# A change to a kernel

A Trainium2 kernel in Tile for eight cores. Each change is traced through the code before it is run; then its result is given, and at the end why.

## The inputs

From the reference program:

~~~python
kernel_name = 'mk_adaln_d1_jaxref_r4_da528c'
~~~

The reference program's inputs, by name, type and shape, before any split over the cores:

~~~text
L0_attn_x: bfloat16 [32, 512, 256]
L0_attn_decay_logit: bfloat16 [256]
L0_attn_W: bfloat16 [256, 256]
L0_attn_b: bfloat16 [256]
L0_attn_conv_w: bfloat16 [256, 1, 5]
L0_attn_conv_b: bfloat16 [256]
L0_ffn_Wp1: bfloat16 [256, 128]
L0_ffn_bp1: bfloat16 [128]
L0_ffn_Wp2: bfloat16 [128, 8]
L0_ffn_bp2: bfloat16 [8]
L0_ffn_W1: bfloat16 [8, 256, 512]
L0_ffn_b1: bfloat16 [8, 512]
L0_ffn_W2: bfloat16 [8, 512, 256]
L0_ffn_b2: bfloat16 [8, 256]
L0_ffn_Wo: bfloat16 [256, 256]
L0_ffn_bo: bfloat16 [256]
L0_c: bfloat16 [32, 256]
L0_wmod: bfloat16 [256, 1536]
~~~

## The kernel

This version passes the check below. Lines that stand in the diff are not repeated here, as marked.

~~~python
from concourse import bass, mybir
from concourse.libnrt import (
    PhysicalAddress,
    get_dma_mask_from_physical,
    logical_to_physical_core_id,
)
from concourse.masks import make_identity
BF = mybir.dt.bfloat16
F32 = mybir.dt.float32
U32 = mybir.dt.uint32
ACT = mybir.ActivationFunctionType
ALU = mybir.AluOpType
ET = mybir.EngineType
ALL8 = ("core_a", "core_b", "hbm")
NB = 4
T = 512
D = 256
E = 8
F = 512
EPS = 1e-5
def input_shard_spec():
    return {
        "L0_attn_x": (ALL8, None, None),
        "L0_c": (ALL8, None),
        "L0_ffn_W2": (ALL8, None, None),
    }
class Kernel:
    def __init__(self, tc, ins, outs, pools):
        self.tc, self.nc, self.ins, self.out = tc, tc.nc, ins, outs[0]
        self.cst, self.wrk, self.sml, self.pst, self.psx, self.psf, self.pso = pools
        self.t = [dict() for _ in range(NB)]
    def loads(self):
        nc, cst, ins = self.nc, self.cst, self.ins
        x = ins["L0_attn_x"]
        self.recv = cst.tile([128, NB, 7, 4, D], BF, name="recv")
# ... lines 36 to 45 stand in the diff
        self.wo = cst.tile([128, 2, D], BF, name="wo")
        self.cw = cst.tile([128, 2, 5], BF, name="cw")
        self.w1 = cst.tile([128, 2, E, F], BF, name="w1")
# ... lines 49 to 167 stand in the diff
                nc.tensor.transpose(pw[:, k, e], self.w[:, e, k * 128:(k + 1) * 128], self.ident[:])
        nc.scalar.activation(self.wT[:], pw[:].rearrange("p k e c -> p k (e c)"), ACT.Copy)
# ... lines 170 to 247 stand in the diff
        nc.gpsimd.memset(h[:, :, 0:2], 0.0)
        nc.gpsimd.memset(h[:, :, T + 2:T + 4], 0.0)
        pts = []
        for k in range(2):
            pt = self.pst.tile([128, 4, 128], BF, name="pt")
            for j in range(4):
                nc.tensor.transpose(pt[:, j], t["z1"][:, j, k * 128:(k + 1) * 128], self.ident[:])
            pts.append(pt)
        for k in range(2):
            nc.scalar.activation(h[:, k, 2:T + 2], pts[k][:].rearrange("p a b -> p (a b)"), ACT.Identity,
                                 bias=self.hbi[:, k, b:b + 1], scale=self.hsc[:, k, b:b + 1])
# ... lines 259 to 274 stand in the diff
                                     self.dg[:, k * 5 + tap],
                                     start=(q == 0 and k == 0 and tap == 0), stop=False,
                                     skip_group_check=True)
    def wmm(self, b, half):
# ... lines 279 to 284 stand in the diff
    def x1(self, b, half):
        nc, t = self.nc, self.t[b]
        if half == 0:
# ... lines 288 to 320 stand in the diff
        pts = []
        for k in range(2):
            pt = self.pst.tile([128, 4, 128], BF, name="pt")
            for j in range(4):
                nc.tensor.transpose(pt[:, j], t["z2"][:, j, k * 128:(k + 1) * 128], self.ident[:])
# ... lines 326 to 332 stand in the diff
        for k in range(2):
            nc.tensor.matmul(pl[:], self.wp1[:, k], t["h2"][:, k, T - 1:T], start=(k == 0), stop=(k == 1))
        t["gl"] = gl = self.sml.tile([128, 1], BF, name="gl")
# ... lines 336 to 358 stand in the diff
    def w2s(self, b):
        nc, t = self.nc, self.t[b]
# ... lines 361 to 404 stand in the diff
            rpa = PhysicalAddress.from_phys(root, node_id=arm.node_id_4)
            me = int(arm) % 128
            for i, (sem, lo, hi) in enumerate(parts):
                if rank == 0:
                    if i == 0:
                        cc.wait_entry_barrier(synchronizes=[recv[:]])
                    total = 0
# ... lines 412 to 425 stand in the diff
        tc.sbuf_pool(name="wrk", bufs=2) as wrk,
        tc.sbuf_pool(name="sml", bufs=4) as sml,
        tc.psum_pool(name="pst", bufs=2) as pst,
        tc.psum_pool(name="psx", bufs=2) as psx,
        tc.psum_pool(name="psf", bufs=2) as psf,
# ... lines 431 to 524 stand in the diff
~~~

## The check

Each version is built for the chip and then run in the instruction-level simulator with its race detector on. The run must end, and the outputs must be finite and agree with the reference within bounds. A version can fail by a data race, a semaphore race, a deadlock, NaN or inf, wrong values, a read of memory that it has not written, or a refusal by the build. The simulator fills memory that was never written with NaN and refuses most reads of bytes that still belong to an earlier tile. Tile gives a tile its slot at its first write; tiles of one tag take their slots in the order in which the code first writes them, while other ready work may be reordered; a deadlock over slots is found when the kernel is built.

## Change 1, to the kernel above

~~~diff
--- before.py
+++ after.py
@@ -36,10 +36,10 @@
         self.w2o_all = cst.tile([128, E, 4, D], BF, name="w2o_all")
         self.w2o_mine = cst.tile([128, 4, D], BF, name="w2o_mine")
         self.x = [cst.tile([128, 4, D], BF, name=f"x{b}") for b in range(NB)]
-        self.xp = [cst.tile([128, 4, D], BF, name=f"xp{b}") for b in range(NB)]
-        self.sma = cst.tile([5, D], BF, name="sma")
-        self.smb = cst.tile([11, D], BF, name="smb")
+        self.sma = cst.tile([7, D], BF, name="sma")
         self.b1r = cst.tile([E, F], BF, name="b1r")
+        self.b2r = cst.tile([E, D], BF, name="b2r")
+        self.bor = cst.tile([E, D], BF, name="bor")
         self.wmod = cst.tile([128, 2, 6 * D], BF, name="wmod")
         self.w = cst.tile([128, 2, D], BF, name="w")
         self.w2 = cst.tile([128, 4, D], BF, name="w2")
@@ -49,119 +49,139 @@
         self.wp1 = cst.tile([128, 2, 128], BF, name="wp1")
         self.wp2 = cst.tile([128, E], BF, name="wp2")
         self.bp1 = cst.tile([128, 1], BF, name="bp1")
-        self.bp2 = cst.tile([128, E], BF, name="bp2")
+        self.bp2 = cst.tile([1, E], BF, name="bp2")
+        self.ident = cst.tile([128, 128], BF, name="ident")
+        self.mhalf = cst.tile([128, 4], F32, name="mhalf")
         def row(ap, n=1):
             return ap.rearrange("(o f) -> o f", o=1).broadcast_to([n, ap.shape[0]])
         def xload(b, lo, hi):
             nc.sync.dma_start(out=self.x[b][:, lo:hi],
                               in_=x[b, lo * 128:hi * 128].rearrange("(j p) c -> p j c", p=128))
-        make_identity_tile = cst.tile([128, 128], BF, name="ident")
-        self.ident = make_identity_tile
+        nc.vector.memset(self.mhalf[:], -0.5)
+        warm = cst.tile([128, 1], F32, name="warm")
+        nc.scalar.activation(warm[:], self.mhalf[:, 0:1], ACT.Gelu)
+        nc.sync.dma_start(out=self.sma[0:NB], in_=ins["L0_c"][:, :])
         xload(0, 0, 2)
-        nc.scalar.dma_start(out=self.sma[0:NB], in_=ins["L0_c"][:, :])
-        nc.scalar.dma_start(out=self.sma[NB:NB + 1], in_=row(ins["L0_attn_decay_logit"]))
+        nc.sync.dma_start(out=self.sma[NB:NB + 1], in_=row(ins["L0_attn_decay_logit"]))
+        xload(0, 2, 4)
         nc.scalar.dma_start(out=self.cw[:], in_=ins["L0_attn_conv_w"].rearrange("(k p) o t -> p k (o t)", p=128))
-        xload(0, 2, 4)
+        make_identity(nc, self.ident[:])
+        nc.gpsimd.dma_start(out=self.sma[5:6], in_=row(ins["L0_attn_b"]))
+        nc.gpsimd.dma_start(out=self.sma[6:7], in_=row(ins["L0_attn_conv_b"]))
         wm = ins["L0_wmod"].rearrange("(k p) n -> p k n", p=128)
         nc.sync.dma_start(out=self.wmod[:, :, 0:3 * D], in_=wm[:, :, 0:3 * D])
+        nc.sync.dma_start(out=self.w[:], in_=ins["L0_attn_W"].rearrange("(k p) n -> p k n", p=128))
         nc.sync.dma_start(out=self.wmod[:, :, 3 * D:], in_=wm[:, :, 3 * D:])
-        nc.sync.dma_start(out=self.w[:], in_=ins["L0_attn_W"].rearrange("(k p) n -> p k n", p=128))
+        xload(1, 0, 4)
         nc.sync.dma_start(out=self.w2[:], in_=ins["L0_ffn_W2"][0].rearrange("(k p) n -> p k n", p=128))
         nc.sync.dma_start(out=self.wo[:], in_=ins["L0_ffn_Wo"].rearrange("(k p) n -> p k n", p=128))
-        xload(1, 0, 4)
-        make_identity(nc, self.ident[:])
-        nc.gpsimd.dma_start(out=self.smb[0:1], in_=row(ins["L0_attn_b"]))
-        nc.gpsimd.dma_start(out=self.smb[1:2], in_=row(ins["L0_attn_conv_b"]))
-        nc.gpsimd.dma_start(out=self.smb[2:3], in_=row(ins["L0_ffn_bo"]))
-        nc.gpsimd.dma_start(out=self.smb[3:11], in_=ins["L0_ffn_b2"][:, :])
         nc.sync.dma_start(out=self.wp1[:], in_=ins["L0_ffn_Wp1"].rearrange("(k p) n -> p k n", p=128))
         nc.sync.dma_start(out=self.wp2[:], in_=ins["L0_ffn_Wp2"][:, :])
         nc.sync.dma_start(out=self.b1r[:], in_=ins["L0_ffn_b1"][:, :])
+        nc.sync.dma_start(out=self.b2r[:], in_=ins["L0_ffn_b2"][:, :])
+        nc.sync.dma_start(out=self.bor[:], in_=row(ins["L0_ffn_bo"], E))
         nc.sync.dma_start(out=self.bp1[:], in_=ins["L0_ffn_bp1"].rearrange("(p o) -> p o", o=1))
-        nc.sync.dma_start(out=self.bp2[:], in_=row(ins["L0_ffn_bp2"], 128))
+        nc.sync.dma_start(out=self.bp2[:], in_=row(ins["L0_ffn_bp2"]))
+        xload(2, 0, 4)
         W1 = ins["L0_ffn_W1"]
         for k in range(2):
             nc.sync.dma_start(out=self.w1[:, k], in_=W1[:, k * 128:(k + 1) * 128, :].rearrange("e p f -> p e f"))
-        xload(2, 0, 4)
         xload(3, 0, 4)
-    def consts(self):
-        nc, cst = self.nc, self.cst
-        self.mhalf = cst.tile([128, 4], F32, name="mhalf")
-        nc.vector.memset(self.mhalf[:], -0.5)
-        warm = cst.tile([128, 1], F32, name="warm")
-        nc.scalar.activation(warm[:], self.mhalf[:, 0:1], ACT.Gelu)
-    def mod_setup(self):
+    def mod_in(self):
         nc, cst = self.nc, self.cst
         pt = self.pst.tile([128, 2, 8], BF, name="pt")
         for k in range(2):
-            nc.tensor.transpose(pt[:, k, 0:5], self.sma[:, k * 128:(k + 1) * 128], self.ident[0:5, 0:5])
-        ct = cst.tile([128, 2, 5], F32, name="ct")
-        th = cst.tile([128, 2, 5], F32, name="th")
+            nc.tensor.transpose(pt[:, k, 0:5], self.sma[0:5, k * 128:(k + 1) * 128], self.ident[0:5, 0:5])
+        self.ct = ct = cst.tile([128, 2, 5], F32, name="ct")
+        self.th = th = cst.tile([128, 2, 5], F32, name="th")
         nc.scalar.activation(th[:], pt[:, :, 0:5], ACT.Tanh, scale=0.5)
-        nc.vector.tensor_copy(ct[:], pt[:, :, 0:5])
-        sg = cst.tile([128, 2, 5], F32, name="sg")
-        nc.vector.tensor_scalar(sg[:], th[:], 0.5, 0.5, ALU.mult, ALU.add)
+        self.a = sg = cst.tile([128, 2, 5], F32, name="sg")
         self.scT = cst.tile([128, 2, NB], BF, name="scT")
-        nc.vector.tensor_tensor(self.scT[:], sg[:, :, 0:NB], ct[:, :, 0:NB], ALU.mult)
-        self.a = sg
         self.oma = cst.tile([128, 2], F32, name="oma")
-        nc.vector.tensor_scalar(self.oma[:], th[:, :, NB], -0.5, 0.5, ALU.mult, ALU.add)
-        psm = self.psf.tile([128, 6, 2, NB], F32, name="pf")
-        for m in (0, 1, 2, 3, 4, 5):
+        return [
+            lambda: nc.vector.tensor_copy(ct[:], pt[:, :, 0:5]),
+            lambda: nc.vector.tensor_scalar(sg[:], th[:], 0.5, 0.5, ALU.mult, ALU.add),
+            lambda: nc.vector.tensor_tensor(self.scT[:], sg[:, :, 0:NB], ct[:, :, 0:NB], ALU.mult),
+            lambda: nc.vector.tensor_scalar(self.oma[:], th[:, :, NB], -0.5, 0.5, ALU.mult, ALU.add),
+        ]
+    def mods(self, g):
+        nc, cst = self.nc, self.cst
+        psm = self.psf.tile([128, 3, 2, NB], F32, name="pf")
+        for i in range(3):
             for blk in range(2):
                 for k in range(2):
-                    nc.tensor.matmul(
-                        psm[:, m, blk], self.wmod[:, k, m * D + blk * 128:m * D + blk * 128 + 128],
-                        self.scT[:, k], start=(k == 0), stop=(k == 1))
-        md = cst.tile([128, 6, 2, NB], F32, name="md")
-        nc.vector.tensor_copy(md[:], psm[:])
-        g3 = md[:, 2:6:3]
-        ab = cst.tile([128, 2, 2, NB], F32, name="ab")
-        s2 = cst.tile([128, 2, 2, NB], F32, name="s2")
-        gg = cst.tile([128, 2, 2, NB], F32, name="gg")
-        for i, m in enumerate((2, 5)):
-            nc.vector.scalar_tensor_tensor(ab[:, i], md[:, m], -1.0, md[:, m], ALU.mult, ALU.max)
-            nc.vector.tensor_scalar(s2[:, i], md[:, m], 0.0, 2.0, ALU.is_ge, ALU.mult)
-        nc.vector.tensor_scalar(ab[:], ab[:], 0.25, None, ALU.max)
-        nc.vector.scalar_tensor_tensor(gg[:], s2[:], -1.0, ab[:], ALU.add, ALU.mult)
-        self.md, self.ga, self.gb = md, gg[:, 0], gg[:, 1]
-        self.hsc = cst.tile([128, 2, NB], F32, name="hsc")
-        self.hbi = cst.tile([128, 2, NB], F32, name="hbi")
-        self.h2sc = cst.tile([128, 2, NB], F32, name="h2sc")
+                    c0 = (3 * g + i) * D + blk * 128
+                    nc.tensor.matmul(psm[:, i, blk], self.wmod[:, k, c0:c0 + 128], self.scT[:, k],
+                                     start=(k == 0), stop=(k == 1))
+        md = cst.tile([128, 3, 2, NB], F32, name=f"md{g}")
+        ab = cst.tile([128, 2, NB], F32, name=f"ab{g}")
+        s2 = cst.tile([128, 2, NB], F32, name=f"s2{g}")
+        gg = cst.tile([128, 2, NB], F32, name=f"gg{g}")
+        sc = cst.tile([128, 2, NB], F32, name=f"sc{g}")
+        bi = cst.tile([128, 2, NB], F32, name=f"bi{g}")
+        v = nc.vector
+        if g == 0:
+            self.ga, self.hsc, self.hbi = gg, sc, bi
+            tail = [
+                lambda: v.scalar_tensor_tensor(sc[:], md[:, 1], 1.0, gg[:], ALU.add, ALU.mult),
+                lambda: v.tensor_tensor(bi[:], md[:, 0], gg[:], ALU.mult),
+            ]
+        else:
+            self.gb, self.h2sc, self.h2bi = gg, sc, md[:, 0]
+            tail = [lambda: v.tensor_scalar(sc[:], md[:, 1], 1.0, None, ALU.add)]
+        return [
+            lambda: v.tensor_copy(md[:], psm[:]),
+            lambda: v.scalar_tensor_tensor(ab[:], md[:, 2], -1.0, md[:, 2], ALU.mult, ALU.max),
+            lambda: v.tensor_scalar(s2[:], md[:, 2], 0.0, 2.0, ALU.is_ge, ALU.mult),
+            lambda: v.tensor_scalar(ab[:], ab[:], 0.25, None, ALU.max),
+            lambda: v.scalar_tensor_tensor(gg[:], s2[:], -1.0, ab[:], ALU.add, ALU.mult),
+        ] + tail
+    def iga_setup(self):
+        nc, cst = self.nc, self.cst
         self.iga = cst.tile([128, 2, NB], F32, name="iga")
-        nc.vector.scalar_tensor_tensor(self.hsc[:], md[:, 1], 1.0, self.ga, ALU.add, ALU.mult)
-        nc.vector.tensor_tensor(self.hbi[:], md[:, 0], self.ga, ALU.mult)
-    def mod_setup2(self):
-        nc, cst = self.nc, self.cst
-        md = self.md
-        nc.vector.reciprocal(self.iga[:], self.ga)
-        nc.vector.tensor_tensor(self.iga[:], self.iga[:], self.oma[:].unsqueeze(2).broadcast_to([128, 2, NB]), ALU.mult)
-        nc.vector.tensor_scalar(self.h2sc[:], md[:, 4], 1.0, None, ALU.add)
-        self.rowv = cst.tile([128, 3, 2, NB], BF, name="rowv")
-        nc.vector.tensor_copy(self.rowv[:, 0], self.ga)
-        nc.vector.tensor_scalar(self.rowv[:, 1], self.gb, 0.3, None, ALU.mult)
-        pt = self.pst.tile([128, 2, 12], BF, name="pt")
-        for k in range(2):
-            nc.tensor.transpose(pt[:, k, 0:11], self.smb[:, k * 128:(k + 1) * 128], self.ident[0:11, 0:11])
-        self.sbT = cst.tile([128, 2, 11], F32, name="sbT")
-        nc.vector.tensor_copy(self.sbT[:], pt[:, :, 0:11])
-        bs = cst.tile([128, 2], F32, name="bs")
-        nc.vector.tensor_tensor(bs[:], self.sbT[:, :, 0], self.sbT[:, :, 1], ALU.add)
-        nc.vector.tensor_tensor(self.rowv[:, 2], self.ga, bs[:].unsqueeze(2).broadcast_to([128, 2, NB]), ALU.mult)
-    def rows(self, b):
+        self.rowv = cst.tile([128, 2, 2, NB], BF, name="rowv")
+        return [
+            lambda: nc.vector.reciprocal(self.iga[:], self.ga[:]),
+            lambda: nc.vector.tensor_copy(self.rowv[:, 0], self.ga[:]),
+            lambda: nc.vector.tensor_tensor(self.iga[:], self.iga[:],
+                                            self.oma[:].unsqueeze(2).broadcast_to([128, 2, NB]), ALU.mult),
+        ]
+    def attn_bias(self):
+        nc, cst = self.nc, self.cst
+        pt = self.pst.tile([128, 2, 8], BF, name="pt")
+        for k in range(2):
+            nc.tensor.transpose(pt[:, k, 0:7], self.sma[:, k * 128:(k + 1) * 128], self.ident[0:7, 0:7])
+        bs = cst.tile([128, 2, 2], F32, name="bs")
+        bt = cst.tile([128, 2], F32, name="bt")
+        gbc = cst.tile([128, 2, NB], BF, name="gbc")
+        nc.vector.tensor_copy(bs[:], pt[:, :, 5:7])
+        nc.vector.tensor_tensor(bt[:], bs[:, :, 0], bs[:, :, 1], ALU.add)
+        nc.vector.tensor_tensor(gbc[:], self.ga[:], bt[:].unsqueeze(2).broadcast_to([128, 2, NB]), ALU.mult)
+        pr = self.pst.tile([NB, 2, 128], BF, name="pt")
+        for k in range(2):
+            nc.tensor.transpose(pr[:, k], gbc[:, k], self.ident[:])
+        self.abias = cst.tile([NB, D], BF, name="abias")
+        nc.vector.tensor_copy(self.abias[:], pr[:].rearrange("p k c -> p (k c)"))
+    def onehots(self):
+        nc, cst = self.nc, self.cst
+        self.oneh = cst.tile([E, E, 128], BF, name="oneh")
+        nc.gpsimd.tensor_copy(self.oneh[:], self.ident[0:E, 0:E].unsqueeze(2).broadcast_to([E, E, 128]))
+    def rows(self, v):
         nc = self.nc
-        self.t[b]["rbc"] = r = self.cst.tile([128, 3, D], BF, name=f"rbc{b}")
-        for lo, hi in ((0, 2), (2, 3)):
+        r = self.cst.tile([128, NB, D], BF, name=f"rbc{v}")
+        for h in range(2):
             ps = self.psf.tile([128, 2, D], F32, name="pf")
-            for v in range(lo, hi):
+            for q in range(2):
                 for k in range(2):
-                    nc.tensor.matmul(ps[:, v - lo, k * 128:(k + 1) * 128],
+                    b = 2 * h + q
+                    nc.tensor.matmul(ps[:, q, k * 128:(k + 1) * 128],
                                      self.rowv[:, v, k, b:b + 1].broadcast_to([128, 128]), self.ident[:],
                                      start=True, stop=True)
-            nc.scalar.activation(r[:, lo:hi], ps[:, 0:hi - lo], ACT.Copy)
+            nc.scalar.activation(r[:, 2 * h:2 * h + 2], ps[:], ACT.Copy)
+        return r
     def wt_setup(self):
         nc, cst = self.nc, self.cst
-        self.wT = cst.tile([128, 2, D], F32, name="wT")
+        self.wT = cst.tile([128, 2, D], BF, name="wT")
         pw = self.pst.tile([128, 2, 2, 128], BF, name="pt")
         for k in range(2):
             for e in range(2):
@@ -170,78 +190,80 @@
     def dg_setup(self):
         nc, cst = self.nc, self.cst
         self.dg = cst.tile([128, 10, 128], BF, name="dg")
-        nc.gpsimd.tensor_tensor(
-            self.dg[:], self.ident[:].unsqueeze(1).broadcast_to([128, 10, 128]),
-            self.cw[:].rearrange("p k t -> p (k t)").unsqueeze(2).broadcast_to([128, 10, 128]), ALU.mult)
+        cwf = cst.tile([128, 10], F32, name="cwf")
+        nc.gpsimd.tensor_copy(cwf[:], self.cw[:].rearrange("p k t -> p (k t)"))
+        for i in range(5):
+            nc.scalar.activation(self.dg[:, i], self.ident[:], ACT.Copy, scale=cwf[:, i:i + 1])
+        return [lambda i=i: nc.vector.tensor_scalar(self.dg[:, i], self.ident[:], cwf[:, i:i + 1], None, ALU.mult)
+                for i in range(5, 10)]
     def wga(self, b):
         nc = self.nc
-        t = self.t[b]
-        t["wga"] = wg = self.wrk.tile([128, 2, D], BF, name="wga")
-        for k in range(2):
-            nc.vector.scalar_tensor_tensor(wg[:, k], self.wT[:, k], self.iga[:, k, b:b + 1], t["rbc"][:, 0],
-                                           ALU.mult, ALU.mult)
-    def xprime(self, b):
-        self.nc.gpsimd.tensor_tensor(
-            self.xp[b][:], self.x[b][:], self.t[b]["rbc"][:, 2:3].broadcast_to([128, 4, D]), ALU.add)
-    def fold(self):
-        nc, cst = self.nc, self.cst
-        w2T = cst.tile([128, 2, F], BF, name="w2T")
+        wt = self.cst.tile([128, 2, D], F32, name=f"wgt{b}", tag="wgt")
+        self.t[b]["wga"] = wg = self.cst.tile([128, 2, D], BF, name=f"wga{b}")
+        nc.gpsimd.tensor_tensor(wt[:], self.wT[:], self.iga[:, :, b:b + 1].broadcast_to([128, 2, D]), ALU.mult)
+        nc.gpsimd.tensor_tensor(wg[:], wt[:], self.rga[:, b:b + 1, :].broadcast_to([128, 2, D]), ALU.mult)
+    def dgb_setup(self):
+        nc = self.nc
+        self.dgb = self.cst.tile([128, NB, 2, 128], BF, name="dgb")
+        nc.gpsimd.tensor_tensor(
+            self.dgb[:].rearrange("p b k c -> p (b k) c"),
+            self.ident[:].unsqueeze(1).broadcast_to([128, NB * 2, 128]),
+            self.gbT[:].rearrange("p b k -> p (b k)").unsqueeze(2).broadcast_to([128, NB * 2, 128]), ALU.mult)
+    def fold_t(self):
+        nc, cst = self.nc, self.cst
+        self.w2T = w2T = cst.tile([128, 2, F], BF, name="w2T")
         for k in range(2):
             pw = self.pst.tile([128, 4, 128], BF, name="pt")
             for m in range(4):
                 nc.tensor.transpose(pw[:, m], self.w2[:, m, k * 128:(k + 1) * 128], self.ident[:])
             nc.scalar.activation(w2T[:, k], pw[:].rearrange("p a b -> p (a b)"), ACT.Copy)
+    def fold_m(self):
+        nc = self.nc
         for h in range(2):
             pw = self.pso.tile([128, 2, D], F32, name="po")
             for q in range(2):
                 m = 2 * h + q
                 for k in range(2):
-                    nc.tensor.matmul(pw[:, q], w2T[:, k, m * 128:(m + 1) * 128], self.wo[:, k],
+                    nc.tensor.matmul(pw[:, q], self.w2T[:, k, m * 128:(m + 1) * 128], self.wo[:, k],
                                      start=(k == 0), stop=(k == 1))
             nc.scalar.activation(self.w2o_mine[:, 2 * h:2 * h + 2], pw[:], ACT.Copy)
     def bias_setup(self):
         nc, cst = self.nc, self.cst
-        self.seltab = cst.tile([128, 6, E], F32, name="seltab")
-        pb = self.pst.tile([128, 4, E], BF, name="pt")
+        pb = self.pst.tile([128, 6, E], BF, name="pt")
         for m in range(4):
             nc.tensor.transpose(pb[:, m], self.b1r[:, m * 128:(m + 1) * 128], self.ident[0:E, 0:E])
-        nc.vector.tensor_copy(self.seltab[:, 0:4], pb[:])
+        for k in range(2):
+            nc.tensor.transpose(pb[:, 4 + k], self.b2r[:, k * 128:(k + 1) * 128], self.ident[0:E, 0:E])
+        self.b1T = cst.tile([128, 4, E], F32, name="b1T")
+        nc.vector.tensor_copy(self.b1T[:], pb[:, 0:4])
         b2T = cst.tile([128, 2, E], BF, name="b2T")
-        nc.vector.tensor_copy(b2T[:], self.sbT[:, :, 3:11])
-        pd = self.pso.tile([128, 2, E], F32, name="po")
-        for o in range(2):
-            for k in range(2):
-                nc.tensor.matmul(pd[:, o], self.wo[:, k, o * 128:(o + 1) * 128], b2T[:, k],
-                                 start=(k == 0), stop=(k == 1))
-        for o in range(2):
-            nc.vector.tensor_scalar(self.seltab[:, 4 + o], pd[:, o], self.sbT[:, o, 2:3], 0.3, ALU.add, ALU.mult)
+        nc.vector.tensor_copy(b2T[:], pb[:, 4:6])
+        pd = self.pso.tile([E, D], F32, name="po")
+        for k in range(2):
+            nc.tensor.matmul(pd[:], b2T[:, k], self.wo[:, k], start=(k == 0), stop=(k == 1))
+        dl = cst.tile([E, D], BF, name="dl")
+        nc.vector.tensor_tensor(dl[:], pd[:], self.bor[:], ALU.add)
+        self.dlg = cst.tile([E, NB, D], BF, name="dlg")
+        nc.vector.tensor_tensor(self.dlg[:], self.rgb[0:E], dl[:].unsqueeze(1).broadcast_to([E, NB, D]), ALU.mult)
         self.bp1f = cst.tile([128, 1], F32, name="bp1f")
         nc.vector.tensor_copy(self.bp1f[:], self.bp1[:])
-        self.bp2f = cst.tile([128, E], F32, name="bp2f")
-        nc.vector.tensor_copy(self.bp2f[:], self.bp2[:])
-        self.iota = cst.tile([128, E], F32, name="iota")
-        for e in range(E):
-            nc.vector.memset(self.iota[:, e:e + 1], float(e))
-    def ln1_stats(self, b, js=range(4)):
-        nc, t = self.nc, self.t[b]
-        if "mv1" not in t:
-            t["st1"] = self.sml.tile([128, 4, 6], F32, name="st1")
-            t["mv1"] = self.sml.tile([128, 4, 2], F32, name="mv1")
-            t["ve1"] = self.sml.tile([128, 4], F32, name="ve1")
-            t["rs1"] = self.sml.tile([128, 4], F32, name="rs1")
-        for j in js:
-            nc.vector.bn_stats(t["st1"][:, j], self.x[b][:, j])
-            nc.vector.bn_aggr(t["mv1"][:, j], t["st1"][:, j])
-        lo, hi = js[0], js[-1] + 1
-        nc.vector.tensor_scalar(t["ve1"][:, lo:hi], t["mv1"][:, lo:hi, 1], EPS, None, ALU.add)
-        nc.gpsimd.tensor_tensor(t["rs1"][:, lo:hi], t["ve1"][:, lo:hi], self.mhalf[:, lo:hi], ALU.pow)
-    def z1(self, b, js=range(4)):
-        nc, t = self.nc, self.t[b]
-        if "z1" not in t:
-            t["z1"] = self.wrk.tile([128, 4, D], BF, name="z1")
-        for j in js:
-            nc.vector.tensor_scalar(t["z1"][:, j], self.x[b][:, j], t["mv1"][:, j, 0:1], t["rs1"][:, j:j + 1],
-                                    ALU.subtract, ALU.mult)
+    def ln1_stats(self, b):
+        nc, t = self.nc, self.t[b]
+        st = self.sml.tile([128, 4, 6], F32, name="st1")
+        t["mv1"] = mv = self.sml.tile([128, 4, 2], F32, name="mv1")
+        ve = self.sml.tile([128, 4], F32, name="ve1")
+        t["rs1"] = rs = self.sml.tile([128, 4], F32, name="rs1")
+        def last():
+            nc.vector.tensor_scalar(ve[:], mv[:, :, 1], EPS, None, ALU.add)
+            nc.gpsimd.tensor_tensor(rs[:], ve[:], self.mhalf[:], ALU.pow)
+        return ([lambda j=j: nc.vector.bn_stats(st[:, j], self.x[b][:, j]) for j in range(4)]
+                + [lambda j=j: nc.vector.bn_aggr(mv[:, j], st[:, j]) for j in range(4)] + [last])
+    def z1(self, b):
+        nc, t = self.nc, self.t[b]
+        t["z1"] = z = self.wrk.tile([128, 4, D], BF, name="z1")
+        return [lambda j=j: nc.vector.tensor_scalar(z[:, j], self.x[b][:, j], t["mv1"][:, j, 0:1],
+                                                    t["rs1"][:, j:j + 1], ALU.subtract, ALU.mult)
+                for j in range(4)]
     def tr1(self, b):
         nc, t = self.nc, self.t[b]
         t["h"] = h = self.wrk.tile([128, 2, T + 4], BF, name="h")
@@ -259,16 +281,16 @@
     def scan(self, b):
         nc, t = self.nc, self.t[b]
         t["s"] = s = self.wrk.tile([128, 2, T], BF, name="s")
-        for k in range(2):
-            nc.vector.tensor_tensor_scan(s[:, k], self.a[:, k, NB:NB + 1].broadcast_to([128, T]),
-                                         t["h"][:, k, 2:T + 2], 0.0, ALU.mult, ALU.add)
+        return [lambda k=k: nc.vector.tensor_tensor_scan(
+            s[:, k], self.a[:, k, NB:NB + 1].broadcast_to([128, T]), t["h"][:, k, 2:T + 2], 0.0, ALU.mult, ALU.add)
+            for k in range(2)]
     def conv(self, b, half):
         nc, t = self.nc, self.t[b]
         px = self.psx.tile([128, 2, D], F32, name="px")
         t[f"px{half}"] = px
-        for q in range(2):
-            j = 2 * half + q
-            for k in range(2):
+        for k in range(2):
+            for q in range(2):
+                j = 2 * half + q
                 for tap in range(5):
                     nc.tensor.matmul(px[:, q, k * 128:(k + 1) * 128],
                                      t["h"][:, k, j * 128 + tap:j * 128 + tap + 128],
@@ -279,6 +301,8 @@
         nc, t = self.nc, self.t[b]
         for q in range(2):
             j = 2 * half + q
+            nc.tensor.matmul(t[f"px{half}"][:, q], self.oneh[0:NB, b, :], self.abias[:],
+                             start=False, stop=False, skip_group_check=True)
             for k in range(2):
                 nc.tensor.matmul(t[f"px{half}"][:, q], t["s"][:, k, j * 128:(j + 1) * 128], t["wga"][:, k],
                                  start=False, stop=(k == 1), skip_group_check=True)
@@ -288,33 +312,33 @@
             t["x1"] = self.wrk.tile([128, 4, D], BF, name="x1")
             t["sm2"] = self.sml.tile([128, 4], F32, name="sm2")
             t["sq2"] = self.sml.tile([128, 4], F32, name="sq2")
-        for q in range(2):
-            j = 2 * half + q
-            nc.vector.scalar_tensor_tensor(t["x1"][:, j], t[f"px{half}"][:, q], 1.0, self.xp[b][:, j],
+        def one(j, q):
+            nc.vector.scalar_tensor_tensor(t["x1"][:, j], t[f"px{half}"][:, q], 1.0, self.x[b][:, j],
                                            ALU.mult, ALU.add, accum_out=t["sm2"][:, j:j + 1])
-    def sq(self, b, half):
-        nc, t = self.nc, self.t[b]
-        for q in range(2):
-            j = 2 * half + q
             scr = self.wrk.tile([128, D], BF, name="scr")
             nc.scalar.activation(scr[:], t["x1"][:, j], ACT.Square, accum_out=t["sq2"][:, j:j + 1])
+        return [lambda q=q: one(2 * half + q, q) for q in range(2)]
     def ln2(self, b):
         nc, t = self.nc, self.t[b]
         t["mu2"] = mu = self.sml.tile([128, 4], F32, name="mu2")
         m2 = self.sml.tile([128, 4], F32, name="m2")
         ve = self.sml.tile([128, 4], F32, name="ve2")
         t["rs2"] = rs = self.sml.tile([128, 4], F32, name="rs2")
-        nc.vector.tensor_scalar(mu[:], t["sm2"][:], 1.0 / D, None, ALU.mult)
-        nc.vector.tensor_tensor(m2[:], mu[:], mu[:], ALU.mult)
-        nc.vector.scalar_tensor_tensor(ve[:], t["sq2"][:], 1.0 / D, m2[:], ALU.mult, ALU.subtract)
-        nc.vector.tensor_scalar(ve[:], ve[:], 0.0, EPS, ALU.max, ALU.add)
-        nc.gpsimd.tensor_tensor(rs[:], ve[:], self.mhalf[:], ALU.pow)
+        def last():
+            nc.vector.tensor_scalar(ve[:], ve[:], 0.0, EPS, ALU.max, ALU.add)
+            nc.gpsimd.tensor_tensor(rs[:], ve[:], self.mhalf[:], ALU.pow)
+        return [
+            lambda: nc.vector.tensor_scalar(mu[:], t["sm2"][:], 1.0 / D, None, ALU.mult),
+            lambda: nc.vector.tensor_tensor(m2[:], mu[:], mu[:], ALU.mult),
+            lambda: nc.vector.scalar_tensor_tensor(ve[:], t["sq2"][:], 1.0 / D, m2[:], ALU.mult, ALU.subtract),
+            last,
+        ]
     def z2(self, b):
         nc, t = self.nc, self.t[b]
         t["z2"] = z = self.wrk.tile([128, 4, D], BF, name="z2")
-        for j in range(4):
-            nc.vector.tensor_scalar(z[:, j], t["x1"][:, j], t["mu2"][:, j:j + 1], t["rs2"][:, j:j + 1],
-                                    ALU.subtract, ALU.mult)
+        return [lambda j=j: nc.vector.tensor_scalar(z[:, j], t["x1"][:, j], t["mu2"][:, j:j + 1],
+                                                    t["rs2"][:, j:j + 1], ALU.subtract, ALU.mult)
+                for j in range(4)]
     def tr2(self, b):
         nc, t = self.nc, self.t[b]
         t["h2"] = h2 = self.wrk.tile([128, 2, T], BF, name="h2")
@@ -326,7 +350,7 @@
             pts.append(pt)
         for k in range(2):
             nc.scalar.activation(h2[:, k], pts[k][:].rearrange("p a b -> p (a b)"), ACT.Identity,
-                                 bias=self.md[:, 3, k, b:b + 1], scale=self.h2sc[:, k, b:b + 1])
+                                 bias=self.h2bi[:, k, b:b + 1], scale=self.h2sc[:, k, b:b + 1])
     def r1(self, b):
         nc, t = self.nc, self.t[b]
         pl = self.pso.tile([128, 1], F32, name="po")
@@ -336,23 +360,16 @@
         nc.scalar.activation(gl[:], pl[:], ACT.Gelu, bias=self.bp1f[:])
     def r2(self, b):
         nc, t = self.nc, self.t[b]
-        pg = self.pso.tile([128, E], F32, name="po")
-        nc.tensor.matmul(pg[:], t["gl"][:].broadcast_to([128, 128]), self.wp2[:], start=True, stop=True)
-        lg = self.sml.tile([128, E], F32, name="lg")
-        nc.vector.tensor_tensor(lg[:], pg[:], self.bp2f[:], ALU.add)
-        mx = self.sml.tile([128, 8], F32, name="mx")
-        t["ix"] = ix = self.sml.tile([128, 8], U32, name="ix")
-        nc.vector.max_with_indices(mx[:], ix[:], lg[:])
-        ixf = self.sml.tile([128, 1], F32, name="ixf")
-        nc.vector.tensor_copy(ixf[:], ix[:, 0:1])
-        oh = self.sml.tile([128, E], F32, name="oh")
-        nc.vector.tensor_scalar(oh[:], self.iota[:], ixf[:], None, ALU.is_equal)
-        pr = self.sml.tile([128, 6, E], F32, name="pr")
-        nc.vector.tensor_tensor(pr[:], self.seltab[:], oh[:].unsqueeze(1).broadcast_to([128, 6, E]), ALU.mult)
-        t["sel"] = sel = self.sml.tile([128, 6], F32, name="sel")
-        nc.vector.tensor_reduce(sel[:], pr[:], mybir.AxisListType.X, ALU.add)
-        t["rbi"] = rbi = self.sml.tile([128, 2], F32, name="rbi")
-        nc.vector.tensor_tensor(rbi[:], sel[:, 4:6], self.gb[:, :, b], ALU.mult)
+        pg = self.pso.tile([1, E], F32, name="po")
+        nc.tensor.matmul(pg[:], t["gl"][:], self.wp2[:], start=True, stop=True)
+        lg = self.sml.tile([1, E], F32, name="lg")
+        mx = self.sml.tile([1, 8], F32, name="mx")
+        t["ix"] = ix = self.sml.tile([1, 8], U32, name="ix")
+        return [
+            lambda: nc.vector.tensor_tensor(lg[:], pg[:], self.bp2[:], ALU.add),
+            lambda: nc.vector.max(mx[:], lg[:]),
+            lambda: nc.vector.max_index(ix[:], mx[:], lg[:]),
+        ]
     def load_sel(self, b, engine):
         return self.nc.values_load(self.t[b]["ix"][0:1, 0:1], engines=[engine], min_val=0, max_val=E - 1,
                                    skip_runtime_bounds_check_because="argmax over 8 experts")
@@ -361,44 +378,43 @@
         sel = self.load_sel(b, ET.Pool)
         t["w2s"] = w = self.wrk.tile([128, 4, D], BF, name="w2s")
         nc.gpsimd.tensor_tensor(w[:].unsqueeze(1), self.w2o_all[:, bass.ds(sel, 1)],
-                                t["rbc"][:, 1:2].unsqueeze(1).broadcast_to([128, 1, 4, D]), ALU.mult)
-    def res(self, b, k):
-        nc, t = self.nc, self.t[b]
-        if k == 0:
-            t["rT"] = self.wrk.tile([128, 2, T], BF, name="rT")
-        nc.scalar.activation(t["rT"][:, k], t["h2"][:, k], ACT.Identity,
-                             bias=t["rbi"][:, k:k + 1], scale=self.gb[:, k, b:b + 1])
-    def ffn1(self, b):
-        nc, t = self.nc, self.t[b]
-        sel = self.load_sel(b, ET.PE)
-        t["h3"] = h3 = self.wrk.tile([128, 4, T], BF, name="h3")
-        for m in range(4):
+                                self.rgb[:, b:b + 1].unsqueeze(1).broadcast_to([128, 1, 4, D]), ALU.mult)
+    def ffn1(self, b, ms=range(4)):
+        nc, t = self.nc, self.t[b]
+        if "sel" not in t:
+            t["sel"] = self.load_sel(b, ET.PE)
+            t["sela"] = self.load_sel(b, ET.Activation)
+            t["h3"] = self.wrk.tile([128, 4, T], BF, name="h3")
+        sel, sela, h3 = t["sel"], t["sela"], t["h3"]
+        for m in ms:
             pf = self.psf.tile([128, T], F32, name="pf")
             for k in range(2):
                 nc.tensor.matmul(pf[:], self.w1[:, k, bass.ds(sel, 1), m * 128:(m + 1) * 128],
                                  t["h2"][:, k], start=(k == 0), stop=(k == 1))
-            if m == 0:
-                self.res(b, 0)
-            nc.scalar.activation(h3[:, m], pf[:], ACT.Gelu, bias=t["sel"][:, m:m + 1])
-        self.res(b, 1)
-    def ffn2(self, b, half):
+            nc.scalar.activation(h3[:, m], pf[:], ACT.Gelu, bias=self.b1T[:, m, bass.ds(sela, 1)])
+    def ffn2(self, b, half, fine=False):
         nc, t = self.nc, self.t[b]
         if half == 0:
             t["x2"] = self.wrk.tile([128, 4, D], BF, name="x2")
         po = self.pso.tile([128, 2, D], F32, name="po")
         for q in range(2):
             j = 2 * half + q
+            for k in range(2):
+                nc.tensor.matmul(po[:, q, k * 128:(k + 1) * 128], t["h2"][:, k, j * 128:(j + 1) * 128],
+                                 self.dgb[:, b, k], start=(q == 0 and k == 0), stop=False, skip_group_check=True)
+            nc.tensor.matmul(po[:, q], self.oneh[:, bass.ds(t["sel"], 1), :], self.dlg[:, b],
+                             start=False, stop=False, skip_group_check=True)
             for m in range(4):
                 nc.tensor.matmul(po[:, q], t["h3"][:, m, j * 128:(j + 1) * 128], t["w2s"][:, m],
-                                 start=(q == 0 and m == 0), stop=False, skip_group_check=True)
-            for k in range(2):
-                nc.tensor.matmul(po[:, q, k * 128:(k + 1) * 128], t["rT"][:, k, j * 128:(j + 1) * 128],
-                                 self.ident[:], start=False, stop=(k == 1), skip_group_check=True)
-        nc.vector.tensor_tensor(t["x2"][:, 2 * half:2 * half + 2], po[:], t["x1"][:, 2 * half:2 * half + 2], ALU.add)
+                                 start=False, stop=(m == 3), skip_group_check=True)
+        def add(lo, hi):
+            nc.vector.tensor_tensor(t["x2"][:, 2 * half + lo:2 * half + hi], po[:, lo:hi],
+                                    t["x1"][:, 2 * half + lo:2 * half + hi], ALU.add)
+        return [lambda: add(0, 1), lambda: add(1, 2)] if fine else [lambda: add(0, 2)]
     def send(self, b, parts):
         tc, nc, cc, out, recv = self.tc, self.nc, self.cc, self.out, self.recv
         x2 = self.t[b]["x2"]
-        ov = out.rearrange("n (j p) c -> n p j c", p=128)
+        ov = out.rearrange("(r n) (j p) c -> n p r j c", n=NB, p=128)
         for arm in tc.SwitchCoreId([ET.Pool, ET.SP], n=512):
             rank = arm.logical % 8
             root = logical_to_physical_core_id(arm.logical - rank, arm.node_id_4, trn_type="TRN2")
@@ -412,14 +428,20 @@
                     for r in range(1, 8):
                         ph = logical_to_physical_core_id(arm.logical + r, arm.node_id_4, trn_type="TRN2")
                         total += bin(get_dma_mask_from_physical(ph, root)).count("1")
-                    nc.sync.dma_start(out=ov[b, :, lo:hi], in_=x2[:, lo:hi])
+                    nc.sync.dma_start(out=ov[b, :, 0, lo:hi], in_=x2[:, lo:hi])
                     cc.wait_inc(sem, total, acquire=[recv[:, b, :, lo:hi]])
-                    for r in range(1, 8):
-                        nc.sync.dma_start(out=ov[r * NB + b, :, lo:hi], in_=recv[:, b, r - 1, lo:hi])
+                    for j in range(lo, hi):
+                        nc.sync.dma_start(out=ov[b, :, 1:8, j], in_=recv[:, b, :, j])
                 else:
                     cc.remote_dma(recv[:, b, rank - 1, lo:hi], x2[:, lo:hi], remote_sem=sem,
                                   pid=rpa.pnc, routing_id=rpa.rid,
                                   dma_engine_mask=get_dma_mask_from_physical(me, root))
+def run(*seqs):
+    seqs = [list(s) for s in seqs]
+    while any(seqs):
+        for s in seqs:
+            if s:
+                s.pop(0)()
 def kernel(tc, ins, outs):
     with (
         tc.sbuf_pool(name="cst", bufs=1) as cst,
@@ -431,94 +453,120 @@
         tc.psum_pool(name="pso", bufs=2) as pso,
     ):
         K = Kernel(tc, ins, outs, (cst, wrk, sml, pst, psx, psf, pso))
+        K.recv = None
         with tc.manual_schedule():
             K.loads()
-            K.consts()
-            K.dg_setup()
-            K.ln1_stats(0, range(0, 2))
-            K.ln1_stats(0, range(2, 4))
-            K.mod_setup()
-            K.z1(0)
-            K.tr1(0)
-            K.mod_setup2()
-            K.fold()
-            K.wt_setup()
-            K.rows(0)
-            K.wga(0)
-            K.scan(0)
-            K.xprime(0)
-        with tc.collective(
-            replica_groups=[list(range(8))], shared_outs=[K.w2o_all[:], K.recv[:]], sems=2 + NB
-        ) as cc:
-            K.cc = cc
-            sems = cc.sems
-            with tc.manual_schedule():
-                inc = cc.remote_dma_broadcast_einops(
-                    K.w2o_all[:].rearrange("p r m o -> p r (m o)"),
-                    K.w2o_mine[:].rearrange("p m o -> p (m o)"),
-                    remote_sem=sems[0], repeat="R p f -> S p R f")
-                K.conv(0, 0)
-                K.conv(0, 1)
-                K.ln1_stats(1)
-                K.z1(1)
-                K.wmm(0, 0)
-                K.x1(0, 0)
-                K.sq(0, 0)
-                K.wmm(0, 1)
-                K.x1(0, 1)
-                K.sq(0, 1)
-                K.tr1(1)
-                K.rows(1)
-                K.bias_setup()
-                K.xprime(1)
-                K.ln2(0)
-                K.wga(1)
-                K.scan(1)
-                K.z2(0)
-                K.conv(1, 0)
-                K.conv(1, 1)
-                K.ln1_stats(2)
-                K.z1(2)
-                K.tr1(2)
-                K.rows(2)
-                K.xprime(2)
-                cc.wait_inc(sems[0], inc, acquire=[K.w2o_all[:]])
-                for i in range(NB):
-                    K.tr2(i)
-                    if i + 1 < NB:
-                        K.wmm(i + 1, 0)
-                        K.wmm(i + 1, 1)
-                    K.r1(i)
-                    if i + 1 < NB:
-                        K.x1(i + 1, 0)
-                        K.sq(i + 1, 0)
-                        K.x1(i + 1, 1)
-                        K.sq(i + 1, 1)
-                    if i + 2 < NB:
-                        K.conv(i + 2, 0)
-                    K.r2(i)
-                    if i + 2 < NB:
-                        K.conv(i + 2, 1)
-                    if i + 3 < NB:
-                        K.ln1_stats(i + 3)
-                        K.z1(i + 3)
+            body(K, tc)
+    return None
+def body(K, tc):
+    nc = K.nc
+    with tc.collective(
+        replica_groups=[list(range(8))], shared_outs=[K.w2o_all[:], K.recv[:]], sems=3 + NB
+    ) as cc:
+        K.cc = cc
+        sems = cc.sems
+        min_ = K.mod_in()
+        st0 = K.ln1_stats(0)
+        dg = K.dg_setup()
+        run(st0[0:2])
+        run(min_, st0[2:4])
+        run(st0[4:])
+        run(dg)
+        m0 = K.mods(0)
+        run(m0, K.z1(0))
+        K.wt_setup()
+        K.tr1(0)
+        K.conv(0, 0)
+        m1 = K.mods(1)
+        run(K.iga_setup(), m1)
+        K.gbT = cst_gb(K)
+        K.rga = K.rows(0)
+        K.onehots()
+        K.wga(0)
+        K.attn_bias()
+        run(K.scan(0), [])
+        K.conv(0, 1)
+        st1 = K.ln1_stats(1)
+        run(st1)
+        K.fold_t()
+        K.fold_m()
+        run(K.z1(1))
+        inc = cc.remote_dma_broadcast_einops(
+            K.w2o_all[:].rearrange("p r m o -> p r (m o)"),
+            K.w2o_mine[:].rearrange("p m o -> p (m o)"),
+            remote_sem=sems[0], repeat="R p f -> S p R f")
+        K.wmm(0, 0)
+        K.wmm(0, 1)
+        K.tr1(1)
+        run(K.x1(0, 0))
+        run(K.x1(0, 1))
+        K.rgb = K.rows(1)
+        K.wga(1)
+        K.conv(1, 0)
+        K.conv(1, 1)
+        st2 = K.ln1_stats(2)
+        run(st2, K.ln2(0))
+        K.bias_setup()
+        run(K.z2(0))
+        run(K.scan(1))
+        run(K.z1(2))
+        K.tr1(2)
+        K.dgb_setup()
+        K.wga(2)
+        cc.wait_inc(sems[0], inc, acquire=[K.w2o_all[:]])
+        for i in range(NB):
+            if i < NB - 1:
+                K.tr2(i)
+                K.wmm(i + 1, 0)
+                K.wmm(i + 1, 1)
+                K.r1(i)
+                run(K.x1(i + 1, 0))
+                run(K.x1(i + 1, 1))
+                if i + 2 < NB:
+                    K.conv(i + 2, 0)
+                ro = K.r2(i)
+                l2 = K.ln2(i + 1)
+                if i + 3 < NB:
+                    run(K.ln1_stats(i + 3), ro)
                     K.w2s(i)
-                    if i + 1 < NB:
-                        K.ln2(i + 1)
-                    K.ffn1(i)
-                    if i + 2 < NB:
-                        K.wga(i + 2)
-                        K.scan(i + 2)
-                    if i + 1 < NB:
-                        K.z2(i + 1)
-                    if i + 3 < NB:
-                        K.tr1(i + 3)
-                        K.rows(i + 3)
-                        K.xprime(i + 3)
-                    K.ffn2(i, 0)
-                    K.ffn2(i, 1)
-                    if i + 1 < NB:
-                        K.send(i, [(sems[1 + i], 0, 4)])
-                    else:
-                        K.send(i, [(sems[1 + i], 0, 2), (sems[2 + i], 2, 4)])
-    return None
+                else:
+                    run(ro, l2[:3])
+                    K.w2s(i)
+                    l2 = l2[3:]
+                if i + 2 < NB:
+                    K.conv(i + 2, 1)
+                    run(K.scan(i + 2), l2)
+                else:
+                    run(l2)
+                if i + 3 < NB:
+                    run(K.z1(i + 3))
+                if i + 3 < NB:
+                    K.wga(i + 3)
+                K.ffn1(i)
+                run(K.z2(i + 1))
+                if i + 3 < NB:
+                    K.tr1(i + 3)
+            if i == NB - 2:
+                K.tr2(i + 1)
+                run(K.ffn2(i, 0))
+                K.r1(i + 1)
+                run(K.ffn2(i, 1))
+                ro = K.r2(i + 1)
+                run(ro)
+                K.w2s(i + 1)
+                K.send(i, [(sems[1 + i], 0, 4)])
+            elif i == NB - 1:
+                K.ffn1(i)
+                run(K.ffn2(i, 0))
+                run(K.ffn2(i, 1, fine=True))
+                K.send(i, [(sems[1 + i], 0, 2), (sems[2 + i], 2, 3), (sems[3 + i], 3, 4)])
+            else:
+                run(K.ffn2(i, 0))
+                run(K.ffn2(i, 1))
+                K.send(i, [(sems[1 + i], 0, 4)])
+def cst_gb(K):
+    nc = K.nc
+    nc.vector.tensor_scalar(K.rowv[:, 1], K.gb[:], 0.3, None, ALU.mult)
+    g = K.cst.tile([128, NB, 2], F32, name="gbT")
+    nc.vector.tensor_copy(g[:], K.gb[:].rearrange("p k b -> p b k"))
+    return g
~~~

### Trace

1. The diff, hunk by hunk.
- Tiles: `xp` goes; `sma` becomes [7, D]; `b2r`, `bor` [8, D] are new; `smb` goes; `bp2` becomes [1, E].
- `loads`: `mhalf` and `warm` move in; DMAs are reordered.
- `mod_setup` splits into `mod_in` and `mods(g)`, with three modulation rows per `pf` tile.
- `iga_setup`, `attn_bias`, `onehots`, `rows(v)`: new `rowv` [128,2,2,4], `abias` [4,256], `oneh` [8,8,128], `rga`/`rgb`.
- `wT` becomes BF; `dg` is split between ScalarE and VectorE; `wga` goes to GpSimd through tag `wgt`; `dgb`, `dlg`, `b1T` are new.
- `conv`: k outside q. `wmm`: a bias matmul. `x1`: adds `x`, takes in the Square.
- `r2`: one partition, `max` then `max_index`. `ffn1`: bias indexed by a ScalarE register. `ffn2`: residual and bias through PE.
- `send`: a new view of `out`, stores per j. `run`, `body`: new order, `sems=3 + NB`, three last parts.

2. Setup values. `mod_in` transposes `self.sma[0:5, ...]`; rows 0..3 come from `L0_c`, row 4 from the decay logit. Does the odd count of 5 harm? The Trainium skill says a 2-byte transpose writes in pairs and an odd count zeroes the next half-word. Slot 5 of 8 is zeroed and never read from this tile. `attn_bias` writes 0:7 into a fresh tile and reads 5:7; only slot 7 gets the zero. Rows 5 and 6 are loaded by `nc.gpsimd.dma_start` beforehand.

3. `mods`. For g=0, c0 runs over 0..767, within the first `wmod` DMA; for g=1 over 768..1535, the second. `scT` is written in `run(min_, st0[2:4])`, before `mods(0)`. Each output is a closed start/stop pair of k=0,1, so a later start clearing bits in that bank meets no open group. m=2 and m=5 become `md[:, 2]`; m=3 becomes `h2bi = md[:, 0]`, m=4 `md[:, 1]`. `run` keeps each list's order, so `gg` precedes `sc` and `bi`.

4. `rowv`: who writes each row before its read? Row 0 is `tensor_copy(self.rowv[:, 0], self.ga[:])` in `iga_setup`, run before `K.rows(0)`. Row 1 is written in `cst_gb`, before `K.rows(1)`; `gbT` too, well before `dgb_setup`. `rows` fills `r[:, 0:2]`, then `r[:, 2:4]`, all four b. `rgb` is set before `bias_setup` and the first `w2s`. Every name is assigned before use.

5. The attention bias. `oneh[p, e, c] = ident[p, e]`, so `oneh[0:NB, b, :]` is K=4, M=128 with ones in row b. With `abias` [4, 256] the product puts row b in all 128 output rows. `abias` is ga·(b + conv_b), which the removed `xp` added. `pr` is [4,2,128], from a [128,4] input with the 128 identity: legal. `onehots` and `attn_bias` both precede `wmm(0, 0)`.

6. PSUM flags in `conv`. `px` is 2·256·4 = 2048 bytes, one bank. With k outside, the first matmul is still q=0, k=0, tap=0 with start. The next region (q=1, k=0) finds cleared bits and overwrites, then adds; likewise k=1. `wmm` adds with start False on set bits. Is `px` read early? `run(K.x1(...))` follows `wmm` in the order for both halves. The sum is complete.

7. `ffn2` flags and algebra. `start=(q == 0 and k == 0)` is the first matmul in the `po` bank. The two k halves of q=0 cover 256 columns, q=1 likewise, each overwriting first. Then `oneh[:, ds(sel)]` × `dlg[:, b]` adds row sel, and four m terms follow. `dgb[p,b,k,c]` is ident·gb[p,k,b], so h2ᵀ·dgb gives gb·h2, the old `rT` without its bias. `dlg` is (b2·Wo + bo)·0.3·gb, because `rgb` holds 0.3·gb; the old `rbi` is the same product. This closes on values.

8. Slot cycles, a possible deadlock. `psx` has two slots: conv(1,·) follows x1(0,·); conv(2,·) follows x1(1,·) in trip 0; conv(3,·) follows x1(2,·) in trip 1. `x1(2)` takes x1(0)'s slot, last read by ffn2(0) in trip 0. `h(3)` takes h(1)'s slot, last read by conv(1,·) and scan(1) before the loop. `s(2)` in trip 0 follows wmm(0); `s(3)` in trip 1 follows wmm(1). `h2(3)` in trip 2 takes h2(1)'s slot, last read in ffn2(1). `w2s(3)` takes w2s(1)'s slot, also free after ffn2(1). `x2(2)` waits for send(0), already issued. No tile waits for a release by a later line.

9. `pso`, `pst` and tag `wgt`. In trip 2 the order is po(2,0), pl(3), po(2,1), pg(3), each read before the second successor is written. `tr1` and `tr2` write two `pt` tiles, then read both, which two slots allow. `wgt` has one slot with writer and reader adjacent on Pool; the next `wga` is another pair. The `sml` tags have four slots for four b.

10. Trip order of deferred lists. Trip 0: ln1_stats(3) with ro, w2s(0), conv(2,1), scan(2) with l2, z1(3), wga(3), ffn1(0), z2(1), tr1(3). Trip 1: `run(ro, l2[:3])`, then the remaining item of l2 with scan(3), so `rs2` precedes z2(2). Trip 2: `else: run(l2)`, then z2(3), tr2(3), r1(3), r2(3), w2s(3). Trip 3: ffn1(3), ffn2. No list is dropped.

11. `r2` and registers. `pg` [1, 8] is M=1; `lg` takes one PSUM and one SBUF input, legal on VectorE. E=8 gives `max` eight values. `ix` is U32 and only `[0:1, 0:1]` is loaded. PE uses `t["sel"]`, ScalarE its own `sela`, Pool a third; each is loaded from a tile never rewritten. `b1T` is F32 [128,4,8], giving [128,1] as bias. None of the new GpSimd operands is PSUM: `dgb`, `wga` and `oneh` read SBUF.

12. `send`. `(r n)` with n=4 makes row r·4+b, the old `r * NB + b`. `ov[b, :, 1:8, j]` is [128,7,256], as is `recv[:, b, :, j]`. Part (0,2) stores j=0,1; (2,3) and (3,4) one each, after `wait_inc` on that range. Semaphores: trips 0..2 use 1..3, trip 3 uses 4, 5, 6; seven exist, 0..6. No semaphore serves two sends.

13. Collective nesting. `tc.collective` now opens inside `manual_schedule` and before setup. No local compute or `dma_start` writes `w2o_all` or `recv`, and `fold_m` writes `w2o_mine` before the broadcast. Does space hold? `xp` frees 8 KiB and `wga` and `rT` leave `wrk`, against `wga` 4, `wgt` 2, `rga`/`rgb` 4, `dgb`, `dlg`, `oneh` 6 KiB minus the old `rbc` 6; growth is small.

14. Weighing. No printed line yields a wrong value, an unwritten read or a cycle. The riskiest new access is `b1T[:, m, bass.ds(sela, 1)]` with the one-hot `oneh[:, bass.ds(t["sel"], 1), :]`; `load_sel(b, ET.Activation)` and `load_sel(b, ET.PE)` on an `ix` bounded to 0..7 close it. The residual doubt is the builder's view of the nested contexts. The forecast is a pass.

Verdict before the run: it passes the check (chance of passing: 79 in 100).

### Result

The version passed the check.

## Why change 1 passed

A near version read memory that it had not written, or went out of bounds:

~~~text
concourse.bass_interp.WorkerFailure: Worker process crashed during simulation: 2 (exit code 1), 3 (exit code 1), 6 (exit code 1), 8 (exit code 1)
Worker 2 raised RuntimeError: Attempt to read data for sbuf tensor ix_672 (id: 115) accessed memory that's uninitialized
(The other workers' errors are in this exception's `raised`, and on stderr.)
~~~

From that version to this one:

~~~diff
--- before.py
+++ after.py
@@ -528,5 +528,6 @@
                 l2 = K.ln2(i + 1)
                 if i + 3 < NB:
-                    run(K.ln1_stats(i + 3), ro, [lambda: K.w2s(i)])
+                    run(K.ln1_stats(i + 3), ro)
+                    K.w2s(i)
                 else:
                     run(ro, l2[:3])
~~~

The place that the near version broke is the expert index. `r2` now returns three deferred operations: the add into `lg`, `nc.vector.max`, and `nc.vector.max_index(ix[:], mx[:], lg[:])`. Only the third writes `ix`. `K.w2s` calls `load_sel`, which reads `ix[0:1, 0:1]` on Pool. The load must therefore be issued after the whole list has run.

`run` pops one item from each list per pass. The near version had `run(K.ln1_stats(i + 3), ro, [lambda: K.w2s(i)])`. Its first pass issues one `bn_stats`, the `lg` add, and then `w2s` with its load, while `max` and `max_index` stand in passes two and three. Nothing earlier had written `ix`, so there was no write for the load to depend on. The message agrees: the reading of `ix_672` "accessed memory that's uninitialized". Only trip i=0 enters this branch, since `i + 3 < NB` holds for no other i.

Here `run(K.ln1_stats(i + 3), ro)` empties both lists before `K.w2s(i)`. Trips 1 and 2 use `run(ro, l2[:3])`, and the last expert uses `run(ro)`, each before its `w2s`. `ffn1`, with its PE and ScalarE loads, comes later in all trips.

The deciding rule comes from the code's `run` and the message: a read must be issued after the line that writes its bytes.

The trace in hindsight. The forecast was right. Step 10 decided the point that the near run exposes: it lists "ln1_stats(3) with ro, w2s(0)", which is the safe order, but does not name `max_index` as the only writer of `ix`. Step 11 asked whether the tile is rewritten and step 14 whether the index is bounded; neither asked whether it is written before the load, so that risk was closed only in part. Recounted: seven semaphores 0 to 6, `c0` ranges 0..767 and 768..1535, `px` 2048 bytes, 6 KiB for `dgb`, `dlg` and `oneh`. One conclusion is wrong, without harm: step 13 ends "growth is small", but of the tiles that it names 20 KiB per partition go (`xp` 8, `rbc` 6, and in `wrk` `wga` 2 and `rT` 4) and 16 KiB come, so their use of space falls. The pass settles step 14's doubt about the nested contexts for the build and the simulator; no run on a chip is shown.

To carry over. Where a helper is changed to return deferred operations that a round-robin runner interleaves, find the item that writes each result and check that every consumer is issued after the write in that item, not merely in a later list of the same call.
